# A change to a kernel

A Trainium2 kernel in raw Bass. Each change is traced through the code before it is run; then its result is given, and at the end why.

## The inputs

From the reference program:

~~~python
kernel_name = 'mk_xattn_ffn_d2_seqx_r8_9b742b'
~~~

The reference program's inputs, by name, type and shape:

~~~text
x: float32 [128, 64, 128]
ctx_1024: float32 [128, 64, 128]
mask_SxS2_ik0: int32 [64, 64]
mask_Bx1x1xS2_if1: int32 [128, 1, 1, 64]
L0_xattn_Wq: float32 [128, 128]
L0_xattn_bq: float32 [128]
L0_xattn_Wk: float32 [128, 128]
L0_xattn_bk: float32 [128]
L0_xattn_Wv: float32 [128, 128]
L0_xattn_bv: float32 [128]
L0_xattn_Wo: float32 [128, 128]
L0_xattn_bo: float32 [128]
L0_ffn_Wr: float32 [8, 128]
L0_ffn_Wqkv: float32 [8, 128, 384]
L0_ffn_Wo: float32 [8, 128, 128]
L1_xattn_sa_wq: float32 [128, 128]
L1_xattn_sa_bq: float32 [128]
L1_xattn_sa_wk: float32 [128, 128]
L1_xattn_sa_bk: float32 [128]
L1_xattn_sa_wv: float32 [128, 128]
L1_xattn_sa_bv: float32 [128]
L1_xattn_sa_wo: float32 [128, 128]
L1_xattn_sa_bo: float32 [128]
L1_xattn_ca_wq: float32 [128, 128]
L1_xattn_ca_bq: float32 [128]
L1_xattn_ca_wk: float32 [128, 128]
L1_xattn_ca_bk: float32 [128]
L1_xattn_ca_wv: float32 [128, 128]
L1_xattn_ca_bv: float32 [128]
L1_xattn_ca_wo: float32 [128, 128]
L1_xattn_ca_bo: float32 [128]
L1_xattn_ff_w1: float32 [128, 512]
L1_xattn_ff_b1: float32 [512]
L1_xattn_ff_w2: float32 [512, 128]
L1_xattn_ff_b2: float32 [128]
L1_xattn_g1: float32 [128]
L1_xattn_b1: float32 [128]
L1_xattn_g2: float32 [128]
L1_xattn_b2: float32 [128]
L1_xattn_g3: float32 [128]
L1_xattn_b3: float32 [128]
L1_ffn_router_w: float32 [16, 128]
L1_ffn_bias: float32 [16]
L1_ffn_gate_w: float32 [16, 128, 128]
L1_ffn_up_w: float32 [16, 128, 128]
L1_ffn_down_w: float32 [16, 128, 128]
L1_ffn_sh_gate_w: float32 [128, 256]
L1_ffn_sh_up_w: float32 [128, 256]
L1_ffn_sh_down_w: float32 [256, 128]
~~~

## The kernel

This version passes the check below. Parts that the changes do not touch are left out, as marked.

~~~python
from contextlib import ExitStack
import numpy as np
import concourse.bass as bass
from concourse import mybir
F32 = mybir.dt.float32
BF16 = mybir.dt.bfloat16
I32 = mybir.dt.int32
F32R = mybir.dt.float32r
ALU = mybir.AluOpType
ACT = mybir.ActivationFunctionType
AX = mybir.AxisListType
P = 128
D = 128
S = 64
# ... lines 15 to 17 left out
TILES = 4
GB = 2 * TILES
TOK = TILES * P
NG = BATCH // GB
# ... lines 22 to 27 left out
COLS = {}
_at = 0
for _n, _w in [("a0", ATTN_W), ("ident", P), ("headmask", 4), ("a1", ATTN_W), ("a2", ATTN_W),
               ("g1", D), ("b1", D), ("g2", D), ("b2", D), ("g3", D), ("b3", D), ("ff2b", D),
# ... lines 32 to 38 stand in the diff
FIRST = COLS["a1"][0]
class Signals:
    def __init__(self, nc, prefix):
        self.nc, self.prefix, self.taken = nc, prefix, []
    def __enter__(self):
        return self
    def __exit__(self, *_):
# ... lines 46 to 51 left out
class Layer:
    def __init__(self, C, a, at):
        self.a, self.at = a, at
# ... lines 55 to 70 left out
    def own(self, g):
        return g - self.at
def in_layers(eng, layers, prep, step):
    prep(0, 0, layers[0])
    last = len(layers) * NG - 1
    for n, L in enumerate(layers):
        if n == 0:
            step(L.at, 0, True, L, None, L)
        else:
            step(L.at, 0, False, L, layers[n - 1], L)
        with eng.Fori(0, NG // 2 - 1) as i:
            for s in (1, 0):
                step(i * 2 + (L.at + 2 - s), s, False, L, L, L)
        step(L.at + NG - 1, 1, False, L, L, layers[n + 1] if n + 1 < len(layers) else None)
def attention_phase(nc, ps, C, x_res, y_res, x_in, ctx_in, key_mask, run, ahead=(), setup=None):
    load_x = 0 in run
    post_norm = 0 not in run
    layers = [Layer(C, a, n * NG) for n, a in enumerate(run)]
    crossing = [L for L in layers if L.cross]
    a = run[0]
    with ExitStack() as ctx:
        def sb(name, shape, dt=F32):
            return ctx.enter_context(nc.sbuf_tensor(f"{name}{a}", shape, dt))
        sem = ctx.enter_context(Signals(nc, f"a{a}_"))
# ... lines 95 to 98 left out
        qd = sb("qd", [P, 2, TOK])
        kblk = sb("kblk", [P, 2, GB, HQ, S])
        vblk = sb("vblk", [P, 2, GB, HH, 32])
        srcT = sb("srcT", [P, TOK])
# ... lines 103 to 112 left out
        on = sb("on", [P, 2, 2, D])
        onT = sb("onT", [P, 2, 2 * P])
        if crossing:
            ctxT = sb("ctxT", [P, 2, TOK])
# ... lines 117 to 136 left out
        x_loaded = [sem(f"x_loaded{s}_") for s in (0, 1)]
        c_loaded = [sem(f"c_loaded{s}_") for s in (0, 1)]
        m_loaded = [sem(f"m_loaded{s}_") for s in (0, 1)]
# ... lines 140 to 145 left out
        xn_ready = sem("xn_ready")
# ... lines 147 to 193 left out
        def _(sp):
            def loads(g, s):
# ... lines 196 to 199 left out
                if crossing:
                    sp.dma_start(ctxT[:, s], ctx_in[:, bass.ds(g * TOK, TOK)]).then_inc(c_loaded[s], 16)
# ... lines 202 to 204 left out
            for L in crossing:
                if L.a == 0:
                    sp.dma_start(pk[:, 0:FIRST], setup["pack_in"][:, 0:FIRST]).then_inc(pack_loaded, 16)
                loads(0, 0)
                loads(1, 1)
                if L.a == 0:
                    sp.dma_start(pk[:, FIRST:PACK], setup["pack_in"][:, FIRST:PACK]).then_inc(rest_loaded, 16)
# ... lines 212 to 214 left out
                for buffer, array, loaded_ahead in ahead:
                    sp.dma_start(buffer, array).then_inc(loaded_ahead, 16)
                with sp.Fori(0, NG // 2 - 1) as i:
                    for s in (0, 1):
                        sp.wait_ge(prep_ready, nth(i * 2 + (L.at + s), NP, L.nr("v")))
                        sp.sem_inc(passed, 1)
                        if L.a == 2:
                            sp.wait_ge(kmask_bias, nth(i * 2 + s))
                            sp.sem_inc(passed, 1)
                        loads(i * 2 + (s + 2), s)
        @block.gpsimd
        def _(pool):
            def rows_of(L, g):
                return tiles_of(x_res if L.a == 0 else y_res, L.own(g))
            def inputs_of(L, g, s, two_before):
# ... lines 230 to 235 left out
                else:
# ... lines 237 to 239 left out
                    nc.gpsimd.tensor_copy(xn[:, s], rows_of(L, g)).then_inc(xn_ready, 1)
            def with_bias(L, g, s, first):
                if L.a == 1:
                    pool.wait_ge(xn_ready, nth(g))
# ... lines 244 to 252 left out
                    nc.gpsimd.tensor_tensor(sd2[:, m, :], mv2[:, m, :, 1], C["half"][:, 0:2], ALU.pow
                                            ).then_inc(std2, 1)
# ... lines 255 to 280 left out
        def _(act):
            def norm_apply(L, g, s, two_before):
# ... lines 283 to 291 left out
                last.then_inc(xn_ready, 1)
# ... lines 293 to 370 left out
        def _(dve):
            def norm_stats(L, g, s):
                if not L.pre_norm:
                    return
                if load_x:
                    dve.wait_ge(x_loaded[s], loaded(L, g, s))
                for t in range(TILES):
                    last = nc.vector.bn_stats(stats[:, t, :], tiles_of(x_res, L.own(g), t, 1))
                last.then_inc(stats_done, 1)
                dve.wait_ge(stats_done, nth(g))
                dve.sem_inc(passed, 1)
                for t in range(TILES):
                    last = nc.vector.bn_aggr(mv[:, t, :], stats[:, t, :])
                last.then_inc(moments, 1)
                dve.wait_ge(moments, nth(g))
                nc.vector.tensor_scalar(negmean[:, :], mv[:, :, 0], -1.0, None, ALU.mult)
                nc.vector.tensor_scalar(veps[:, :], mv[:, :, 1], EPS, None, ALU.add).then_inc(var_eps, 1)
# ... lines 388 to 425 left out
            def residual(L, g, s, m):
# ... lines 427 to 430 left out
                xs = xb[:, s, 2 * m:2 * m + 2, :]
                if not L.post_norm:
                    nc.vector.tensor_tensor(tiles_of(x_res, L.own(g), 2 * m, 2), pr, xs, ALU.add).then_inc(resid_done, 1)
                    return
                nc.vector.tensor_tensor(t1[:, m], pr, xs, ALU.add).then_inc(resid_done, 1)
# ... lines 436 to 539 left out
        def _(pe):
            def prep_slot(L, g, s, v, start):
# ... lines 542 to 554 left out
                if what == "xT":
                    pe.wait_ge(xn_ready, nth(g))
# ... lines 557 to 569 left out
            def scores(L, g, s, u):
# ... lines 571 to 576 left out
                if L.a == 1:
                    for hf in (0, 1):
                        for w, rows in strips:
                            for b in (0, 1):
                                nc.tensor.matmul(outs[w][64 * b:64 * b + 64, :], C["identb"][rows, hf, :],
                                                 C["qmask"][rows, hf, :].unsqueeze(1).broadcast_to((32, 2 * HQ, S)),
                                                 start=hf == 0, stop=False)
                if L.a == 2:
                    for w, rows in strips:
                        for b in (0, 1):
                            km = kmb[rows, s].rearrange("p (t b) k -> p b t k", b=2)[:, b, 2 * m:2 * m + 2]
                            nc.tensor.matmul(outs[w][64 * b:64 * b + 64, :], C["oneb"][rows, :],
                                             km.unsqueeze(2).broadcast_to((32, 2, HQ, S)), start=True, stop=False)
                for t in (0, 1):
                    for w, rows in strips:
                        for b in (0, 1):
                            n = 2 * (2 * m + t) + b
                            last = nc.tensor.matmul(outs[w][64 * b:64 * b + 64, t * HQ * S:(t + 1) * HQ * S],
                                                    qd[rows, s, n * S:(n + 1) * S],
                                                    kblk[rows, s, n].rearrange("p h k -> p (h k)"),
# ... lines 597 to 646 left out
            def step(g, s, first, of, before, after):
                for v in range(UNITS):
# ... lines 649 to 659 left out
                    if of.a == 0 and not after and v == 2:
# ... lines 661 to 665 left out
                    if after:
                        prep_slot(after, g + 1, 1 - s, v, False)
# ... lines 668 to 671 left out
                if not after:
# ... lines 673 to 696 left out
def tiles_of(t, g, k=0, n=TILES):
    return t[:, bass.ds(g * TILES + k, n), :]
def across(row, n):
    return row.unsqueeze(1).broadcast_to((P, n, D))
# ... lines 701 to 708 stand in the diff
NT = [tiles_at_most(c) for c in range(len(CHUNKS))]
# ... lines 710 to 717 stand in the diff
        def sb(name, shape, dt=F32):
            return ctx.enter_context(nc.sbuf_tensor("late_" + name, shape, dt))
        sem = ctx.enter_context(Signals(nc, "late_"))
        w1 = C["ff1"].rearrange("p (c n) -> p c n", c=F)
# ... lines 722 to 724 left out
        yT = sb("yT", [P, 2, TOK])
        hT = sb("hT", [P, F, TOK])
# ... lines 727 to 744 left out
        YB = [ps[:, i, :] for i in (4, 5)]
# ... lines 746 to 751 left out
        xnT = sb("xnT", [P, TOK])
        ex = sb("ex", [P, NG * TILES * E])
        BT = max(hi - lo for lo, hi in BATCHES) * TILES
# ... lines 755 to 770 left out
        CT = max(hi - lo for lo, hi in CHUNKS) * TILES
# ... lines 772 to 782 left out
        tid_i = sb("tid_i", [P, NTT], I32)
        is_group = sb("is_group", [P, NTT, EG])
        slot = sb("slot", [P, 2, CT])
        slot_i = sb("slot_i", [P, 2, NG * TILES], I32)
        shared = sb("shared", [P, 3, SH, D])
        s_gate_hi = sb("s_gate_hi", [P, SH, D], F32R)
        s_gate_lo = sb("s_gate_lo", [P, SH, D], F32R)
        s_up_hi = sb("s_up_hi", [P, SH, D], F32R)
        s_up_lo = sb("s_up_lo", [P, SH, D], F32R)
        raw = sb("raw", [P, 2, 2, GE, D])
        down = sb("down", [P, 2, GE, D])
        gate_hi = sb("gate_hi", [P, 2, GE, D], F32R)
        gate_lo = sb("gate_lo", [P, 2, GE, D], F32R)
        up_hi = sb("up_hi", [P, 2, GE, D], F32R)
        up_lo = sb("up_lo", [P, 2, GE, D], F32R)
        x_hi = sb("x_hi", [P, 2, TOK], F32R)
        x_lo = sb("x_lo", [P, 2, TOK], F32R)
        XR = 2
        rows = sb("rows", [P, XR, TILES, RW])
        w16 = sb("w16", [P, TILES, GE, EG])
        w4 = sb("w4", [P, 3, TILES, GE])
        sg = hT[:, 0:2]
        act_ = [hT[:, 2], hT[:, 3], yT[:, 0]]
        acc = yb
        fetched = [zb, sb("fetched1", [P, 2, TILES, D])]
# ... lines 808 to 816 left out
        summed = sem("summed")
# ... lines 818 to 831 left out
        xn_ready = sem("xn_ready")
        xT_ready = sem("xT_ready")
        xT_copied = sem("xT_copied")
# ... lines 835 to 842 left out
        sent_off = [sem(f"sent_off{c}_") for c in range(len(CHUNKS))]
        rows_loaded = [sem(f"rows_loaded{i}_") for i in range(XR)]
        w_loaded = [sem(f"w_loaded{i}_") for i in (0, 1)]
        down_loaded = [sem(f"down_loaded{i}_") for i in (0, 1)]
        w_high = sem("w_high")
        w_split = sem("w_split")
        rows_turned = sem("rows_turned")
# ... lines 850 to 852 left out
        x_split = sem("x_split")
        g_ready = sem("g_ready")
        u_ready = sem("u_ready")
        silu_done = sem("silu_done")
        act_ready = sem("act_ready")
        y_ready = sem("y_ready")
        weighed = sem("weighed")
        stored = [sem(f"stored{s}_") for s in (0, 1)]
# ... lines 861 to 877 stand in the diff
        def _(sp):
            for i, array in enumerate((gate_in, up_in, down_in)):
                sp.dma_start(shared[:, i], array[:, 0:SH, :]).then_inc(sh_loaded, 16)
            sp.wait_ge(zero_set, 1)
            for c, n in enumerate(NT):
                sp.dma_start(sent[c].rearrange("(n p t) w -> p n (t w)", p=P, t=TILES),
                             rows[:, 0].rearrange("p t w -> p (t w)").unsqueeze(1).broadcast_to((P, n, TILES * RW))
                             ).then_inc(zeroed, 16)
            def slots_of(arrays, tile):
                c = chunk_of(tile)
                at = (tile - FROM[c]) * TOK
                return arrays[c][at:at + TOK, :].rearrange("(p t) d -> p t d", t=TILES)
            def experts_of(tile):
                if tile in FROM:
                    sp.wait_ge(placing, (chunk_of(tile) + 1) * NS)
                e = sp.value_load(tid_i[0:1, tile:tile + 1], min_val=0, max_val=EG - 1)
                return bass.ds(e * GE + SH, GE)
            def load_weights(tile):
                if tile >= 2:
                    sp.wait_ge(w_split, tile)
                here = experts_of(tile)
                sp.dma_start(raw[:, tile % 2, 0], gate_in[:, here, :]).then_inc(w_loaded[tile % 2], 16)
# ... lines 900 to 906 stand in the diff
                if tile in FROM:
                    lo, hi = CHUNKS[c]
                    sp.wait_ge(sent_off[c], 16 * 2 * (hi - lo) * TILES)
# ... lines 910 to 918 stand in the diff
            for tile in (0, 1):
                load_rows(tile)
            load_weights(2)
            load_rows(2)
            for tile in range(NTT + 1):
                if tile + 3 < NTT:
                    if tile == FROM[1]:
                        load_rows(tile + 2)
                    if chunk_of(tile) == chunk_of(tile + 3):
                        load_rows(tile + 3)
                    load_weights(tile + 3)
# ... lines 930 to 947 stand in the diff
                if g >= 2:
                    pool.wait_ge(summed, g - 1)
                nc.gpsimd.tensor_tensor(yb[:, g % 2], rows_of(y_res, g), across(C["ff2b"], TILES), ALU.add
                                        ).then_inc(yb_ready, 1)
            def norm_power(g):
                s = g % 2
                pool.wait_ge(moments, nth(g))
                if g >= 2:
                    pool.wait_ge(xn_ready, g - 1)
# ... lines 957 to 964 left out
            def relu_step(g):
                s = g % 2
                pool.wait_ge(r_moments, nth(g))
                nc.gpsimd.tensor_tensor(sd[:, :], r_mv[:, :, 1], C["half"][:, 0:TILES], ALU.pow).then_inc(root_done, 1)
# ... lines 969 to 980 left out
            def split_shared():
                pool.wait_ge(w_high, 1)
                nc.gpsimd.tensor_tensor(s_gate_lo[:, :, :], shared[:, 0], s_gate_hi[:, :, :], ALU.subtract)
                nc.gpsimd.tensor_tensor(s_up_lo[:, :, :], shared[:, 1], s_up_hi[:, :, :], ALU.subtract
                                        ).then_inc(w_split, 1)
            def split_weights(tile):
                s = tile % 2
                pool.wait_ge(w_high, tile + 2)
                nc.gpsimd.tensor_tensor(gate_lo[:, s], raw[:, s, 0], gate_hi[:, s], ALU.subtract)
                nc.gpsimd.tensor_tensor(up_lo[:, s], raw[:, s, 1], up_hi[:, s], ALU.subtract).then_inc(w_split, 1)
            def send(c, at, n):
                lo, hi = CHUNKS[c]
                if at == 0:
                    pool.wait_ge(placing, (c + 1) * NS)
                    pool.wait_ge(xn_ready, hi)
                    pool.wait_ge(zeroed, 32)
                for t in range(lo * TILES + at, min(lo * TILES + at + n, hi * TILES)):
                    for j in (0, 1):
                        nc.gpsimd.indirect_dma_start(sent[c], bass.IndirectOffsetOnAxis(slot_i[:, j, t:t + 1], 0), xw[:, t, :],
                                                     None).then_inc(sent_off[c], 16)
            def fetch(g):
                s = g % 2
                if g >= 2:
                    pool.wait_ge(both_added, g - 1)
                c = 0 if g < CHUNKS[0][1] else 1
                if g == CHUNKS[c][0]:
                    for b in (0, 1):
                        pool.wait_ge(stored[b], tiles_stored(FROM[c] + NT[c], b))
                for j in (0, 1):
                    for t in range(TILES):
                        at = g * TILES + t
                        nc.gpsimd.indirect_dma_start(fetched[s][:, j, t, :], None, done[c],
                                                     bass.IndirectOffsetOnAxis(slot_i[:, j, at:at + 1], 0)
                                                     ).then_inc(fetched_here[s], 16)
            nc.gpsimd.memset(rows[:, 0], 0.0).then_inc(zero_set, 1)
            biased_rows(0)
            for g in range(NG):
# ... lines 1018 to 1036 stand in the diff
        def _(act):
            def copy_yT(g):
                act.wait_ge(yT_ready, nth(g))
                nc.scalar.copy(yT[:, g % 2], XB).then_inc(yT_copied, 1)
            def normal_rows(g):
# ... lines 1042 to 1044 left out
                for t in range(TILES):
                    at = g * TILES + t
                    last = nc.scalar.activation(xw[:, at:at + 1, 0:D], x_res[:, at:at + 1, :], ACT.Identity,
                                                bias=nmr[:, g % 2, t:t + 1], scale=rstd[:, g % 2, t:t + 1])
                last.then_inc(xn_ready, 1)
            def copy_xT(g):
                act.wait_ge(xT_ready, nth(g))
                nc.scalar.copy(xnT[:, :], XB).then_inc(xT_copied, 1)
# ... lines 1053 to 1056 left out
            def relu_step(g):
# ... lines 1058 to 1064 left out
                behind_relu(g)
            def behind_relu(g):
                if 0 <= g - 3 < NG:
                    normal_rows(g - 3)
                if 0 <= g - 4 < NG:
                    route_exp(g - 4)
                if 0 <= g - 3 < NG:
                    copy_xT(g - 3)
            def copy_counts(c):
                lo, hi = CHUNKS[c]
                n = EG * (hi - lo) * TILES
                act.wait_ge(counted, c + 1)
                if c > 0:
                    act.wait_ge(placing, c * NS)
                nc.scalar.copy(total_t[:, 0:n], TOTAL[:, 0:n])
                nc.scalar.copy(rank_s[:, 0:n], RANK[:, 0:n]).then_inc(counts_read, 1)
            def high_shared():
                act.wait_ge(sh_loaded, 48)
                nc.scalar.copy(s_gate_hi[:, :, :], shared[:, 0])
                nc.scalar.copy(s_up_hi[:, :, :], shared[:, 1]).then_inc(w_high, 1)
            def high_weights(tile):
# ... lines 1086 to 1092 stand in the diff
                act.wait_ge(rows_turned, n + 1)
                if n >= 2:
                    act.wait_ge(u_ready, jobs(n - 1))
                nc.scalar.copy(x_hi[:, n % 2], XB).then_inc(x_high, 1)
            def silu(k):
                act.wait_ge(g_ready, k + 1)
                nc.scalar.activation(sg[:, k % 2], GB_[k % 2], ACT.Silu).then_inc(silu_done, 1)
# ... lines 1100 to 1106 stand in the diff
                    act.wait_ge(weighed, k)
                for t in range(TILES):
                    last = nc.scalar.activation(acc[:, tile % 2, t:t + 1, :],
                                                YB[k % 2].rearrange("p (t d) -> p t d", d=D)[:, t:t + 1], ACT.Copy,
                                                scale=w4[:, tile % 3, t, 0:1])
                last.then_inc(weighed, 1)
            copy_yT(0)
            for g in range(NG):
# ... lines 1115 to 1144 stand in the diff
                if g >= 1:
                    pe.wait_ge(yT_copied, g)
                if g - 4 > 0:
                    pe.wait_ge(xT_copied, g - 4)
# ... lines 1149 to 1156 stand in the diff
                for t in range(TILES):
                    last = nc.tensor.transpose(XB[:, t * P:(t + 1) * P], xw[:, g * TILES + t, 0:D], ident)
                last.then_inc(xT_ready, 1)
            def logits(g):
# ... lines 1161 to 1167 stand in the diff
                                            start=True, stop=True)
                last.then_inc(logits_ready, 1)
            def count(c, seen):
                lo, hi = CHUNKS[c]
                pe.wait_ge(routing, NR * (sum(b[1] <= hi for b in BATCHES) - 1) + 17)
                pe.wait_ge(exp_done, seen)
                n = EG * (hi - lo) * TILES
                chosen = gin[:, lo * TILES:hi * TILES, :].rearrange("p t g -> p (t g)")
                nc.tensor.matmul(RANK[:, 0:n], C["tri"], chosen, start=True, stop=True)
                nc.tensor.matmul(TOTAL[:, 0:n], C["ones"], chosen, start=True, stop=True).then_inc(counted, 1)
            def relu_step(g):
# ... lines 1179 to 1185 left out
                if g >= 4:
                    logits(g - 4)
                if g >= 2:
                    pe.wait_ge(summed, g - 1)
# ... lines 1190 to 1196 left out
                if g >= 3:
                    turn_tokens(g - 3)
            def product(out, hi, lo, n):
                nc.tensor.matmul(out, hi, x_lo[:, n % 2], start=True, stop=False)
# ... lines 1201 to 1249 stand in the diff
                                                shared[:, 2, j], start=(j == 0), stop=(j == SH - 1))
                last.then_inc(y_ready, 1)
# ... lines 1252 to 1286 stand in the diff
            def add_to_x(g):
                dve.wait_ge(zb_done, nth(g))
                xs = rows_of(x_res, g)
                V.tensor_tensor(xs, zb[:, g % 2], xs, ALU.add).then_inc(x_done, 1)
            def relu_step(g):
# ... lines 1292 to 1295 left out
                V.tensor_tensor(t1[:, :, :], OUTB[g % 2].rearrange("p (t d) -> p t d", d=D), yb[:, g % 2], ALU.add
                                ).then_inc(summed, 1)
                dve.wait_ge(summed, nth(g))
# ... lines 1299 to 1305 left out
                if g >= 1:
                    add_to_x(g - 1)
                    norm_stats(g - 1)
# ... lines 1309 to 1315 left out
            def norm_stats(g):
                s = g % 2
                dve.wait_ge(x_done, nth(g))
                for t in range(TILES):
                    last = V.bn_stats(stats[:, t, :], x_res[:, g * TILES + t, :])
                last.then_inc(stats_done, 1)
                dve.wait_ge(stats_done, g + 1)
                if g >= 2:
                    dve.wait_ge(nmr_done, g - 1)
                for t in range(TILES):
                    last = V.bn_aggr(mv[:, s, t, :], stats[:, t, :])
                last.then_inc(moments, 1)
            def pairs(t, k):
                return t.rearrange("p (n c) -> p n c", c=2)[:, :, k]
            def route(b, parts):
                lo, hi = BATCHES[b]
# ... lines 1332 to 1339 left out
                def of_groups(t):
                    return t[:, 0:ne].rearrange("p (n c) -> p n c", c=GE)
# ... lines 1342 to 1392 left out
                if 3 in parts:
# ... lines 1394 to 1400 left out
                    V.tensor_tensor(of_groups(part), of_groups(biased), chosen.unsqueeze(2).broadcast_to((P, ng, GE)),
                                    ALU.mult).then_inc(routing, 1)
                if 4 in parts:
                    dve.wait_ge(routing, before(18))
                    V.tensor_tensor(of_groups(ggt), of_groups(part), not_chosen.unsqueeze(2).broadcast_to((P, ng, GE)),
# ... lines 1406 to 1430 left out
                if 7 in parts:
# ... lines 1432 to 1440 left out
                    V.scalar_tensor_tensor(xw[:, tiles, D:RW], t16(w), 2.5, a_tile(winv), ALU.mult, ALU.mult
                                           ).then_inc(routing, 1)
            def find_slots(c, parts):
                lo, hi = CHUNKS[c]
# ... lines 1445 to 1454 left out
                mine = slice(FROM[c], FROM[c] + NT[c])
                if 0 in parts:
# ... lines 1457 to 1470 left out
                    V.tensor_tensor_scan(endt[:, :], C["four_ones"], ntiles[:, :], 0.0, ALU.mult, ALU.add
# ... lines 1472 to 1475 left out
                    V.tensor_scalar(ntiles[:, :], startt[:, :], float(TOK), 0.0, ALU.mult, ALU.add
# ... lines 1477 to 1508 left out
            def low_rows(n):
                dve.wait_ge(x_high, n + 1)
                V.tensor_tensor(x_lo[:, n % 2], XB, x_hi[:, n % 2], ALU.subtract).then_inc(x_split, 1)
            def own_weights(tile):
                if tile in FROM:
                    dve.wait_ge(placing, (chunk_of(tile) + 1) * NS)
                dve.wait_ge(rows_loaded[tile % XR], 16 * (tile // XR + 1))
                if tile >= 1:
                    dve.wait_ge(w4_ready, tile)
                V.tensor_tensor(w16[:, :, :, :], rows[:, tile % XR, :, D:RW].rearrange("p t (g e) -> p t e g", g=EG),
                                is_group[:, tile].unsqueeze(1).unsqueeze(1).broadcast_to((P, TILES, GE, EG)), ALU.mult
# ... lines 1520 to 1614 stand in the diff
    NB = 2 * GT
    N = BATCH // NB
    ASCALE = float(D) ** -0.5
    with ExitStack() as ctx:
        def sb(name, shape, dt=F32):
            return ctx.enter_context(nc.sbuf_tensor("ch_" + name, shape, dt))
        sem = ctx.enter_context(Signals(nc, "ch_"))
# ... lines 1622 to 1638 left out
        count = sb("count", [P, 4 * S])
# ... lines 1640 to 1673 left out
        xn_ready = sem("xn_ready")
# ... lines 1675 to 1705 left out
        def tiles(g, k=0, n=GT):
            return x_res[:, bass.ds(g * GT + k, n), :]
# ... lines 1708 to 1720 left out
        def _(pool):
# ... lines 1722 to 1742 left out
        def _(pe):
            def transpose4(out, tiles4, width=P):
                for n, t in enumerate(tiles4):
# ... lines 1746 to 1750 left out
            def make_xT(g):
                pe.wait_ge(xn_ready, nth(g))
# ... lines 1753 to 1892 left out
        def _(act):
# ... lines 1894 to 1986 left out
        def _(dve):
# ... lines 1988 to 1999 left out
            def norm_apply(g):
# ... lines 2001 to 2006 left out
                last.then_inc(xn_ready, 1)
            def choose(g, s, part):
# ... lines 2009 to 2034 left out
                if part == 3:
# ... lines 2036 to 2038 left out
                    V.tensor_tensor_scan(count[:, :], C["resetmask"], chosen[:, :], 0.0, ALU.mult, ALU.add).then_inc(choosing, 1)
                    dve.wait_ge(choosing, nth(g, NC, 10))
                    V.tensor_tensor(slot[:, :], count[:, :], chosen[:, :], ALU.mult).then_inc(choosing, 1)
# ... lines 2042 to 2080 left out
            def add_out(g):
                for n in (0, 1):
                    dve.wait_ge(out_ready, nth(g, 2, n))
                    xs = tiles(g, 4 * n, 4)
# ... lines 2085 to 2118 left out
def build(nc, x_in, ctx_in, q_mask, key_mask, pack_in, wqkv_in, woe_in, gate_in, up_in, down_in, out):
    with ExitStack() as ctx:
        def sb(name, shape, dt=F32):
            return ctx.enter_context(nc.sbuf_tensor(name, shape, dt))
        ps = ctx.enter_context(nc.psum_tensor("ps", [P, 8, 512], F32))
        pack = sb("pack", [P, PACK])
        x_res = sb("x_res", [P, NG * TILES, D])
        C = {"pack": pack}
        for n, (at, w) in COLS.items():
# ... lines 2128 to 2133 left out
        C["half"] = sb("half", [P, 8])
# ... lines 2135 to 2148 left out
        xw = rows_in[:, :].rearrange("p (t w) -> p t w", w=RW)
# ... lines 2150 to 2153 left out
def kernel(**inputs):
# ... lines 2155 to 2158 left out
    def put(name, v, off=0):
        v = np.asarray(v, np.float32)
        v = v.reshape(v.shape[0], -1)
        at = COLS[name][0] + off
# ... lines 2163 to 2180 left out
    row = np.arange(P)
# ... lines 2182 to 2218 left out
~~~

## The check

Each version is built for the chip and then run in the instruction-level simulator with its race detector on. The run must end, and the outputs must be finite and agree with the reference within bounds. A version can fail by a data race, a semaphore race, a deadlock, NaN or inf, wrong values, a read of memory that it has not written, or a refusal by the build. The simulator fills memory that was never written with NaN and refuses most reads of bytes that still belong to an earlier tile.

## Change 1, to the kernel above

~~~diff
--- before.py
+++ after.py
@@ -32,7 +32,7 @@
                ("negmask", P), ("kiota", 64), ("resetmask", 256), ("trig", P), ("wr", 32),
                ("ff1", 4 * D), ("ff1b", 4), ("ff2", 4 * D), ("router", 16), ("rbias", 64),
                ("ereset", 384), ("glowmask", 16), ("ident4", 2 * S), ("tri", P), ("multiples", 16), ("tileno", 32),
-               ("four_ones", 4), ("treset0", 80), ("treset1", 176)]:
+               ("four_ones", 4), ("treset0", 160), ("treset1", 96)]:
     COLS[_n] = (_at, _w)
     _at += _w
 PACK = _at
@@ -701,8 +701,8 @@
 E, SH = 16, 2
 EG, GE = 4, 4
 RW = D + E
-CHUNKS = ((0, 5), (5, NG))
-BATCHES = ((0, 5), (5, 10), (10, NG))
+CHUNKS = ((0, 10), (10, NG))
+BATCHES = ((0, 4), (4, 8), (8, 10), (10, NG))
 def tiles_at_most(c):
     lo, hi = CHUNKS[c]
     return (2 * (hi - lo) * TOK + EG * (TOK - 1)) // TOK
@@ -710,8 +710,9 @@
 FROM = [0, NT[0]]
 NTT = sum(NT)
 PER_GROUP = [(hi - lo) * TILES * P // TOK for lo, hi in CHUNKS]
-ROUTE0, COUNT_AT, SLOTS0, SEND_AT, SENDS = (8, 9, 10, 11), 10, 11, 12, 3
-ROUTE1, COUNT1_AT, SLOTS1, SEND1_AT, FETCH_AT = (0, 1, 2, 3), 2, 4, 5, 15
+ROUTE_A, ROUTE_B = (7, 8, 9, 10), (11, 12, 13, 14)
+REST_AT, ROUTE_D_AT, COUNT1_AT, FIRST_SPLIT = 4, 8, 13, 8
+SLOTS1, SEND1_AT, SENDS1, FETCH_AT = 1, 2, 3, FROM[1] + 2
 def late_phase(nc, ps, C, x_res, xw, y_res, gate_in, up_in, down_in, sent, done, out):
     F = 4
     with ExitStack() as ctx:
@@ -861,17 +862,17 @@
         fetched_here = [sem(f"fetched_here{s}_") for s in (0, 1)]
         first_added = sem("first_added")
         both_added = sem("both_added")
-        row_summed = sem("row_summed")
-        out_stored = [sem(f"out_stored{s}_") for s in (0, 1)]
+        shared_added = sem("shared_added")
+        out_stored = sem("out_stored")
         block = ctx.enter_context(nc.Block())
         def rows_of(t, g):
             return t[:, g * TILES:(g + 1) * TILES]
         def chunk_of(tile):
             return 0 if tile < FROM[1] else 1
         def jobs(n):
-            return GE * n if n <= NTT else GE * NTT + SH * (n - NTT)
+            return SH * n if n <= NG else SH * NG + GE * (n - NG)
         def results(n):
-            return GE * n if n <= NTT else GE * NTT + (n - NTT)
+            return n if n <= NG else NG + GE * (n - NG)
         def tiles_stored(n, s):
             return 16 * ((n - s + 1) // 2)
         @block.sync
@@ -900,7 +901,7 @@
                 sp.dma_start(raw[:, tile % 2, 1], up_in[:, here, :]).then_inc(w_loaded[tile % 2], 16)
             def load_down(tile):
                 if tile >= 2:
-                    sp.wait_ge(y_ready, results(tile - 1))
+                    sp.wait_ge(y_ready, results(NG + tile - 1))
                 sp.dma_start(down[:, tile % 2], down_in[:, experts_of(tile), :]).then_inc(down_loaded[tile % 2], 16)
             def load_rows(tile):
                 c = chunk_of(tile)
@@ -910,9 +911,13 @@
                 if tile == 0:
                     sp.wait_ge(zeroed, 32)
                 if tile >= XR:
-                    sp.wait_ge(rows_turned, tile - XR + 1)
+                    sp.wait_ge(rows_turned, NG + tile - XR + 1)
                     sp.wait_ge(w4_ready, tile - XR + 1)
                 sp.dma_start(rows[:, tile % XR], slots_of(sent, tile)).then_inc(rows_loaded[tile % XR], 16)
+            def store_rows(g):
+                sp.wait_ge(both_added, g + 1)
+                sp.dma_start(out[g * TOK:(g + 1) * TOK, :].rearrange("(t p) d -> p t d", p=P), rows_of(x_res, g)
+                             ).then_inc(out_stored, 16)
             for tile in (0, 1):
                 load_weights(tile)
                 load_down(tile)
@@ -930,18 +935,16 @@
                 if 0 < tile and tile + 1 < NTT:
                     load_down(tile + 1)
                 if tile > 0:
-                    sp.wait_ge(weighed, results(tile))
+                    sp.wait_ge(weighed, GE * tile)
                     sp.dma_start(slots_of(done, tile - 1), acc[:, (tile - 1) % 2]).then_inc(stored[(tile - 1) % 2], 16)
                 if tile + 1 == FROM[1]:
                     load_rows(tile + 1)
                     load_rows(tile + 2)
-            for g in range(NG):
-                s = (NTT + g) % 2
-                sp.wait_ge(row_summed, g + 1)
-                sp.dma_start(out[g * TOK:(g + 1) * TOK, :].rearrange("(t p) d -> p t d", p=P), acc[:, s]
-                             ).then_inc(out_stored[s], 16)
-            for s in (0, 1):
-                sp.wait_ge(out_stored[s], 16 * (NG // 2))
+                if 0 <= tile - FETCH_AT - 2 < CHUNKS[0][1]:
+                    store_rows(tile - FETCH_AT - 2)
+            for g in range(min(NTT + 1 - FETCH_AT - 2, CHUNKS[0][1]), NG):
+                store_rows(g)
+            sp.wait_ge(out_stored, 16 * NG)
         @block.gpsimd
         def _(pool):
             def biased_rows(g):
@@ -1018,19 +1021,18 @@
                 relu_step(g)
                 if g == 2:
                     split_shared()
-                if g >= SEND_AT:
-                    send(0, SENDS * (g - SEND_AT), SENDS)
             norm_power(NG - 1)
-            send(0, SENDS * (NG - SEND_AT), 4 * NG)
+            half = (CHUNKS[0][1] - CHUNKS[0][0]) * TILES // 2
+            send(0, 0, half)
             split_weights(0)
+            send(0, half, half)
             for tile in range(NTT):
                 if tile + 1 < NTT:
                     split_weights(tile + 1)
                 if SEND1_AT <= tile < FROM[1] - 1:
-                    n = -(-(CHUNKS[1][1] - CHUNKS[1][0]) * TILES // (FROM[1] - 1 - SEND1_AT))
-                    send(1, n * (tile - SEND1_AT), n)
-                if tile >= FETCH_AT and (tile - FETCH_AT) % 2 == 0 and (tile - FETCH_AT) // 2 < CHUNKS[0][1]:
-                    fetch((tile - FETCH_AT) // 2)
+                    send(1, SENDS1 * (tile - SEND1_AT), SENDS1)
+                if 0 <= tile - FETCH_AT < CHUNKS[0][1]:
+                    fetch(tile - FETCH_AT)
             for g in range(*CHUNKS[1]):
                 fetch(g)
         @block.scalar
@@ -1086,7 +1088,7 @@
                 s = tile % 2
                 act.wait_ge(w_loaded[s], 32 * (tile // 2 + 1))
                 if tile >= 2:
-                    act.wait_ge(u_ready, jobs(tile - 1))
+                    act.wait_ge(u_ready, jobs(NG + tile - 1))
                 nc.scalar.copy(gate_hi[:, s], raw[:, s, 0])
                 nc.scalar.copy(up_hi[:, s], raw[:, s, 1]).then_inc(w_high, 1)
             def high_rows(n):
@@ -1100,7 +1102,7 @@
             def weigh_first(tile):
                 k = tile * GE
                 act.wait_ge(w4_ready, tile + 1)
-                act.wait_ge(y_ready, k + 1)
+                act.wait_ge(y_ready, NG + k + 1)
                 if tile >= 2:
                     act.wait_ge(stored[tile % 2], tiles_stored(tile - 1, tile % 2))
                 if k >= 1:
@@ -1115,30 +1117,32 @@
                 relu_step(g)
                 if g == 1:
                     high_shared()
-                if g == COUNT_AT:
+            high_rows(0)
+            for g in range(NG):
+                for j in range(SH):
+                    silu(SH * g + j)
+                    if j == 0 and g + 1 < NG:
+                        high_rows(g + 1)
+                if g == 0:
                     copy_counts(0)
-            for g in range(NG, NG + 4):
-                behind_relu(g)
-            high_weights(0)
-            high_rows(0)
+                if REST_AT <= g < REST_AT + 4:
+                    behind_relu(NG + g - REST_AT)
+                if g == FIRST_SPLIT:
+                    high_weights(0)
+                if g == COUNT1_AT:
+                    copy_counts(1)
+            high_rows(NG)
             for tile in range(NTT):
                 for e in range(GE):
-                    silu(tile * GE + e)
+                    silu(SH * NG + tile * GE + e)
                     if e == 1 and tile + 1 < NTT:
                         high_weights(tile + 1)
-                    if e == 2 and tile + 1 != FROM[1]:
-                        high_rows(tile + 1)
+                    if e == 2 and tile + 1 < NTT and tile + 1 != FROM[1]:
+                        high_rows(NG + tile + 1)
                     if e == 3:
                         weigh_first(tile)
-                if tile == COUNT1_AT:
-                    copy_counts(1)
                 if tile + 1 == FROM[1]:
-                    high_rows(tile + 1)
-            for g in range(NG):
-                for j in range(SH):
-                    silu(jobs(NTT + g) + j)
-                    if j == 0 and g + 1 < NG:
-                        high_rows(NTT + g + 1)
+                    high_rows(NG + tile + 1)
         @block.tensor
         def _(pe):
             def turn_y(g):
@@ -1149,8 +1153,10 @@
                 for t in range(TILES):
                     last = nc.tensor.transpose(XB[:, t * P:(t + 1) * P], y_res[:, g * TILES + t, :], ident)
                 last.then_inc(yT_ready, 1)
-            def turn_tokens(g):
+            def turn_tokens(g, turned=0):
                 pe.wait_ge(yT_copied, min(g + 5, NG))
+                if turned:
+                    pe.wait_ge(x_split, turned)
                 if g >= 1:
                     pe.wait_ge(xT_copied, g)
                 pe.wait_ge(xn_ready, nth(g))
@@ -1161,7 +1167,7 @@
                 pe.wait_ge(xT_copied, nth(g))
                 if g >= 1:
                     pe.wait_ge(exp_done, g)
-                if g > COUNT_AT - 4:
+                if g >= NG - 4:
                     pe.wait_ge(counts_read, 1)
                 for t in range(TILES):
                     last = nc.tensor.matmul(LOGITS[:, t * E:(t + 1) * E], xnT[:, t * P:(t + 1) * P], C["router"],
@@ -1201,49 +1207,56 @@
                 nc.tensor.matmul(out, lo, x_hi[:, n % 2], start=False, stop=False)
                 return nc.tensor.matmul(out, hi, x_hi[:, n % 2], start=False, stop=True)
             def turn_rows(n):
-                if n == 0:
-                    pe.wait_ge(xT_copied, NG)
+                if n <= REST_AT + 1:
+                    pe.wait_ge(xT_copied, NG - 3)
                 else:
+                    pe.wait_ge(xT_copied, min(NG - 3 + n - REST_AT - 1, NG))
+                if n > 0:
                     pe.wait_ge(x_split, n)
-                if n < NTT:
-                    pe.wait_ge(rows_loaded[n % XR], 16 * (n // XR + 1))
+                tile = n - NG
+                if tile < 0:
+                    pe.wait_ge(xn_ready, n + 1)
+                else:
+                    pe.wait_ge(rows_loaded[tile % XR], 16 * (tile // XR + 1))
                 for t in range(TILES):
-                    row = rows[:, n % XR, t, 0:D] if n < NTT else xw[:, (n - NTT) * TILES + t, 0:D]
+                    row = rows[:, tile % XR, t, 0:D] if tile >= 0 else xw[:, n * TILES + t, 0:D]
                     last = nc.tensor.transpose(XB[:, t * P:(t + 1) * P], row, ident)
                 last.then_inc(rows_turned, 1)
-            def products(n, k, e):
+            def products(n, e):
+                k = jobs(n) + e
+                tile = n - NG
                 if e == 0:
                     pe.wait_ge(x_split, n + 1)
-                    if n < NTT:
-                        pe.wait_ge(w_split, n + 2)
+                    pe.wait_ge(w_split, max(tile, -1) + 2)
                 if k >= 2:
                     pe.wait_ge(act_ready, k - 1)
-                if n < NTT:
-                    gh, gl, uh, ul = (w[:, n % 2, e] for w in (gate_hi, gate_lo, up_hi, up_lo))
+                if tile >= 0:
+                    gh, gl, uh, ul = (w[:, tile % 2, e] for w in (gate_hi, gate_lo, up_hi, up_lo))
                 else:
                     gh, gl, uh, ul = (w[:, e] for w in (s_gate_hi, s_gate_lo, s_up_hi, s_up_lo))
                 product(GB_[k % 2], gh, gl, n).then_inc(g_ready, 1)
                 product(UB[k % 2], uh, ul, n).then_inc(u_ready, 1)
             def expert_rows(k):
                 tile, e = k // GE, k % GE
-                pe.wait_ge(act_ready, k + 1)
+                job = SH * NG + k
+                pe.wait_ge(act_ready, job + 1)
                 if e == 0:
                     pe.wait_ge(down_loaded[tile % 2], 16 * (tile // 2 + 1))
                 if k < 2:
-                    pe.wait_ge(summed, NG)
+                    pe.wait_ge(shared_added, NG)
                 else:
                     pe.wait_ge(weighed, k - 1)
                 for t in range(TILES):
-                    last = nc.tensor.matmul(YB[k % 2][:, t * D:(t + 1) * D], act_[k % 3][:, t * P:(t + 1) * P],
+                    last = nc.tensor.matmul(YB[k % 2][:, t * D:(t + 1) * D], act_[job % 3][:, t * P:(t + 1) * P],
                                             down[:, tile % 2, e], start=True, stop=True)
                 last.then_inc(y_ready, 1)
             def shared_rows(g):
-                k = jobs(NTT + g)
+                k = SH * g
                 pe.wait_ge(act_ready, k + SH)
                 if g < 2:
-                    pe.wait_ge(weighed, GE * NTT)
+                    pe.wait_ge(summed, NG)
                 else:
-                    pe.wait_ge(row_summed, g - 1)
+                    pe.wait_ge(shared_added, g - 1)
                 for t in range(TILES):
                     for j in range(SH):
                         last = nc.tensor.matmul(YB[g % 2][:, t * D:(t + 1) * D], act_[(k + j) % 3][:, t * P:(t + 1) * P],
@@ -1252,35 +1265,36 @@
             turn_y(0)
             for g in range(NG):
                 relu_step(g)
-                if g == COUNT_AT:
-                    count(0, g - 3)
-            for g in range(NG, NG + 4):
-                logits(g - 4)
-                if g - 3 < NG:
-                    turn_tokens(g - 3)
             turn_rows(0)
+            for g in range(NG):
+                for j in range(SH):
+                    products(g, j)
+                    if j == 0 and g + 1 < NG:
+                        turn_rows(g + 1)
+                    if j == 0 and g >= 1:
+                        shared_rows(g - 1)
+                if g == 0:
+                    count(0, NG - 4)
+                if REST_AT <= g < REST_AT + 4:
+                    logits(NG - 4 + g - REST_AT)
+                    if g < REST_AT + 3:
+                        turn_tokens(NG - 3 + g - REST_AT, g + 2)
+                if g == COUNT1_AT:
+                    count(1, NG)
+            shared_rows(NG - 1)
+            turn_rows(NG)
             for tile in range(NTT):
                 for e in range(GE):
                     k = tile * GE + e
-                    products(tile, k, e)
+                    products(NG + tile, e)
                     if k >= 2:
                         expert_rows(k - 2)
-                    if e == 1 and tile + 1 != FROM[1]:
-                        turn_rows(tile + 1)
-                if tile == COUNT1_AT:
-                    count(1, NG)
+                    if e == 1 and tile + 1 < NTT and tile + 1 != FROM[1]:
+                        turn_rows(NG + tile + 1)
                 if tile + 1 == FROM[1]:
-                    turn_rows(tile + 1)
+                    turn_rows(NG + tile + 1)
             expert_rows(NTT * GE - 2)
             expert_rows(NTT * GE - 1)
-            for g in range(NG):
-                for j in range(SH):
-                    products(NTT + g, jobs(NTT + g) + j, j)
-                    if j == 0 and g + 1 < NG:
-                        turn_rows(NTT + g + 1)
-                    if j == 0 and g >= 1:
-                        shared_rows(g - 1)
-            shared_rows(NG - 1)
         @block.vector
         def _(dve):
             V = nc.vector
@@ -1520,95 +1534,89 @@
                                 ).then_inc(w4_partly, 1)
                 dve.wait_ge(w4_partly, tile + 1)
                 if tile >= 3:
-                    dve.wait_ge(weighed, results(tile - 2))
+                    dve.wait_ge(weighed, GE * (tile - 2))
                 V.tensor_reduce(w4[:, tile % 3], w16[:, :, :, :], AX.X, ALU.add).then_inc(w4_ready, 1)
-            def product(k, need):
+            def product(k):
                 dve.wait_ge(u_ready, k + 1)
                 dve.wait_ge(silu_done, k + 1)
-                if need > 0:
-                    dve.wait_ge(y_ready, need)
+                if k >= 3:
+                    dve.wait_ge(y_ready, need(k))
                 V.tensor_tensor(act_[k % 3], UB[k % 2], sg[:, k % 2], ALU.mult).then_inc(act_ready, 1)
             def weigh(k):
                 tile, e = k // GE, k % GE
                 if e == 0:
                     return
-                dve.wait_ge(y_ready, k + 1)
+                dve.wait_ge(y_ready, NG + k + 1)
                 dve.wait_ge(weighed, k)
                 y = YB[k % 2].rearrange("p (t d) -> p t d", d=D)
                 for t in range(TILES):
                     last = V.scalar_tensor_tensor(acc[:, tile % 2, t], y[:, t], w4[:, tile % 3, t, e:e + 1],
                                                   acc[:, tile % 2, t], ALU.mult, ALU.add)
                 last.then_inc(weighed, 1)
-            def add_fetched(g, rows_, after):
+            def add_shared(g):
+                dve.wait_ge(y_ready, g + 1)
+                xs = rows_of(x_res, g)
+                V.tensor_tensor(xs, YB[g % 2].rearrange("p (t d) -> p t d", d=D), xs, ALU.add).then_inc(shared_added, 1)
+            def need(k):
+                old = k - 3
+                return old // SH + 1 if old < SH * NG else NG + old - SH * NG + 1
+            def add_fetched(g):
                 s = g % 2
+                xs = rows_of(x_res, g)
                 dve.wait_ge(fetched_here[s], 16 * 2 * TILES * (g // 2 + 1))
-                if after:
-                    dve.wait_ge(*after)
-                V.tensor_tensor(rows_, rows_, fetched[s][:, 0], ALU.add).then_inc(first_added, 1)
+                dve.wait_ge(shared_added, NG)
+                V.tensor_tensor(xs, xs, fetched[s][:, 0], ALU.add).then_inc(first_added, 1)
                 dve.wait_ge(first_added, g + 1)
-                V.tensor_tensor(rows_, rows_, fetched[s][:, 1], ALU.add).then_inc(both_added, 1)
-            def shared_sum(g):
-                n = NTT + g
-                s = n % 2
-                dve.wait_ge(y_ready, results(n + 1))
-                if g < 2:
-                    dve.wait_ge(stored[s], tiles_stored(NTT, s))
-                else:
-                    dve.wait_ge(out_stored[s], 16 * (g // 2))
-                y = YB[g % 2].rearrange("p (t d) -> p t d", d=D)
-                if g < CHUNKS[0][1]:
-                    dve.wait_ge(both_added, CHUNKS[0][1])
-                    V.tensor_tensor(acc[:, s], y, rows_of(x_res, g), ALU.add).then_inc(row_summed, 1)
-                else:
-                    add_fetched(g, rows_of(x_res, g), None)
-                    dve.wait_ge(both_added, g + 1)
-                    V.tensor_tensor(acc[:, s], y, rows_of(x_res, g), ALU.add).then_inc(row_summed, 1)
+                V.tensor_tensor(xs, xs, fetched[s][:, 1], ALU.add).then_inc(both_added, 1)
             for g in range(NG):
                 relu_step(g)
-                for i, at in enumerate(ROUTE0):
-                    if g == at:
+                for i in range(4):
+                    if g == ROUTE_A[i]:
                         route(0, (2 * i, 2 * i + 1))
-                if g == SLOTS0:
+                    if g == ROUTE_B[i]:
+                        route(1, (2 * i, 2 * i + 1))
+                if g == NG - 2:
+                    route(2, (0, 1, 2, 3))
+            low_rows(0)
+            for g in range(NG):
+                for j in range(SH):
+                    product(SH * g + j)
+                    if j == 0 and g + 1 < NG:
+                        low_rows(g + 1)
+                if g == 0:
+                    route(2, (4, 5, 6, 7))
                     find_slots(0, (0, 1, 2))
-            add_to_x(NG - 1)
-            norm_stats(NG - 1)
-            route(1, range(8))
-            low_rows(0)
+                if g == 1:
+                    add_to_x(NG - 1)
+                    norm_stats(NG - 1)
+                if g >= 1:
+                    add_shared(g - 1)
+                if ROUTE_D_AT <= g < ROUTE_D_AT + 8:
+                    route(3, (g - ROUTE_D_AT,))
+            add_shared(NG - 1)
+            low_rows(NG)
             own_weights(0)
             for tile in range(NTT):
                 for e in range(GE):
                     k = tile * GE + e
                     if k >= 3:
                         weigh(k - 3)
-                    product(k, k - 2)
-                    if e == 2 and tile + 1 != FROM[1]:
-                        low_rows(tile + 1)
+                    product(SH * NG + k)
+                    if e == 2 and tile + 1 < NTT and tile + 1 != FROM[1]:
+                        low_rows(NG + tile + 1)
                     if e == 0 and tile + 1 < NTT and tile + 1 != FROM[1]:
                         own_weights(tile + 1)
-                    for i, at in enumerate(ROUTE1):
-                        if e == 1 and tile == at:
-                            route(2, (2 * i, 2 * i + 1))
                 if tile == SLOTS1:
                     find_slots(1, (0, 1, 2))
                 if tile + 1 == FROM[1]:
-                    low_rows(tile + 1)
+                    low_rows(NG + tile + 1)
                     own_weights(tile + 1)
-                if tile > FETCH_AT and (tile - FETCH_AT) % 2 == 0 and (tile - FETCH_AT) // 2 <= CHUNKS[0][1]:
-                    g = (tile - FETCH_AT) // 2 - 1
-                    add_fetched(g, rows_of(x_res, g), None)
+                if 0 <= tile - FETCH_AT - 1 < CHUNKS[0][1]:
+                    add_fetched(tile - FETCH_AT - 1)
             for k in range(GE * NTT - 3, GE * NTT):
                 weigh(k)
-            for g in range(NG):
-                for j in range(SH):
-                    k = jobs(NTT + g) + j
-                    old = k - 3
-                    need = old + 1 if old < GE * NTT else results(NTT + (old - GE * NTT) // SH + 1)
-                    product(k, need)
-                    if j == 0 and g + 1 < NG:
-                        low_rows(NTT + g + 1)
-                if g >= 1:
-                    shared_sum(g - 1)
-            shared_sum(NG - 1)
+            for g in range(min(NTT - FETCH_AT - 1, CHUNKS[0][1]), NG):
+                add_fetched(g)
 def choice_phase(nc, ps, C, x_res, wqkv, woe, w_loaded):
     E, KC = 8, 8
     GT = 8
~~~

### Trace

1. Hunks in order.
- Pack columns: `treset0` 80→160, `treset1` 176→96.
- `CHUNKS`, `BATCHES`: routing split moves from group 5 to group 10, with four batches. This alters NT, FROM and CT.
- Schedule constants: ROUTE_A/B, REST_AT, ROUTE_D_AT, COUNT1_AT, FIRST_SPLIT, SLOTS1, SEND1_AT, SENDS1, FETCH_AT.
- Semaphores: `shared_added` is new, `out_stored` becomes single, `row_summed` goes. `jobs` and `results` now count the shared experts first.
- sync: offset waits, and `store_rows` from `x_res`.
- gpsimd: send in halves, one fetch per tile.
- scalar: shared loop first, the rest of `behind_relu` inside it.
- tensor: `turn_tokens`, `turn_rows`, `products`, `expert_rows`, `shared_rows` on XB, GB_, UB, YB and act_.
- vector: `need`, `add_shared`, `add_fetched`, and spread routes.

2. Sizes. Old 176 = (NG-5)·16 gives NG=16. New widths are 10·16=160 and 6·16=96. NT = (10240+2044)//512 = 23 and (6144+2044)//512 = 15, so NTT=38 as before and FROM[1]=23. The largest batch is 6 groups, 6·4·16=384, the `ereset` width. Largest chunk count n is 160 against 176 before. CT falls from 44 to 40. Pack total is unchanged. The host fill of `treset` is left out.

3. Does routing have its inputs? ROUTE_A at 7 needs groups 0..3. ACT `behind_relu(7)` runs `route_exp(3)`, fed by `logits(3)` in PE step 7, which precedes that step's later waits. ROUTE_B at 11 needs exp of group 7, made in step 11. Batch 2 (8,9) starts at g=14; exp 9 comes in step 13. Route 1 ends with parts 6,7 at g=14 before route 2 begins. Route 3 starts at g=8, and `behind_relu(19)` at g=7 gives `route_exp(15)`. All are available.

4. Can `count(0, 12)` hang? It waits for routing `NR*2+17`. Part 3 of route 2, at relu step 14, supplies that, and `exp_done` 12 comes from `route_exp(11)` in step 15. ACT reaches `copy_counts(0)` after silu(1), and DVE reaches `find_slots(0)` after product(1). `logits(12)` waits `counts_read` 1, so the counts are copied before those logits. `count(1, NG)` at g=13 needs `3*NR+17`; route 3 part 3 runs at DVE g=11. `copy_counts(1)` waits `placing` NS, met at g=0. Closed.

5. XB has two kinds of use. `turn_rows(0)` waits `xT_copied` 13, which is `copy_xT(12)` in ACT step 15. At g=4 PE runs `turn_rows(5)`, `logits(12)`, then `turn_tokens(13, 6)`, which waits `x_split` 6, the sixth split of XB. At g=5 `turn_rows(6)` waits `xT_copied` 14. At g=6 the pair is 15 and `turn_tokens(15, 8)`. At g=7 `turn_rows(8)` waits 16. ACT at g=4 runs `normal_rows(13)`, `route_exp(12)`, `copy_xT(13)`. No overwrite and no cycle.

6. Does Pool block the tail? `norm_power(15)` waits `moments` 16 (DVE g=1) and `xn_ready` 14 (ACT g=4). Neither needs a later Pool instruction: `norm_stats(15)` wants `nmr_done` 14. ACT needs the group-15 result only at g=6. Then `send(0,0,20)`, `split_weights(0)` waiting `w_high` 2 from ACT g=8, and `send(0,20,20)` covers 20..39. ACT g=8 waits for weights that sync loads once `placing` reaches NS. `sent_off[0]` totals 16·2·40=1280, the value awaited.

7. Shared jobs. PE g: `products(g,0)` waits `w_split` 1; `shared_rows(g-1)` waits `act_ready` 2g. DVE product(2g+1) has old=2g-2, so need=g, which is `shared_rows(g-1)`, issued earlier by PE. Product(2g) needs g-1. `act_[k%3]` is therefore read before reuse. `products` waits `act_ready` k-1, covering UB and, through silu_done, GB_ and sg. `x_hi` waits `jobs(n-1)`, exactly the jobs through n-2.

8. First use after the relu stage: hT backs sg and two act_ slots, yT[:,0] the third. The PE relu matmuls that read them precede the matmuls incrementing `g_ready` and `u_ready`; the Trainium skill's TensorE page says MATMULs start and complete in program order. YB: `shared_rows` with g<2 waits `summed` 16; then `shared_added` g-1; `expert_rows` with k<2 waits `shared_added` 16. Banks are handed over in order.

9. Does `add_shared(g)` overwrite `x_res` before `normal_rows(g)` reads it? DVE waits `y_ready` g+1; PE earlier waited `xn_ready` n+1 in `turn_rows(g)`. For g=13 that is 14, ACT g=4. The chain closes it, including group 15.

10. Routed tiles. Job = 32+k. At k=0,1,2 need gives 15,16,16; at k=3 it gives 17, `expert_rows(0)`, issued at PE k=2. `load_down(2)` waits results(17)=20, tile 0 complete. `weigh_first` and `weigh` wait NG+k+1. `own_weights(3)` waits `weighed` 4, so w4 slot 0 is free. The last `turn_rows` is guarded by tile+1<NTT.

11. Chunk border. At sync tile 20 `load_weights(23)` needs `placing` 2NS; `find_slots(1)` runs at DVE tile 1. Pool sends three token tiles per tile from tile 2, done by tile 9; later ranges are empty. At sync tile 22 `load_rows(23)` follows `weighed` 88, which DVE reaches at tile 22 e=2, before its `low_rows(39)`. `sent_off[1]` awaits 768=16·2·24. `load_rows(24)` needs rows_turned 39 and w4_ready 23, both available.

12. Fetch and store. FETCH_AT=25: Pool tile 25 runs `fetch(0)`, waiting stores 12·16 and 11·16, complete after sync tile 23. `weigh_first(24)` waits `stored[0]` 192, so no later store can fill that count. DVE adds group g at tile 26+g; sync stores it at tile 27+g after `both_added` g+1. A middle trip, g=5: fetch at 30 waits both_added 4, made at DVE tile 29. Groups 10..15 are fetched after all 38 stores, added after the last weigh, and stored after loop end. `out_stored` is awaited only at its total of 256. zb reuse follows DVE's last read through weighed and stored.

13. Route 3 runs one part per call, where earlier calls held at least two. A Python local set only under an even part and used under an odd one would stop the build. Most of `route` is left out; `if 3 in parts:`, `if 4 in parts:` and `if 7 in parts:` stand as separate blocks, but the other bodies cannot be settled.

14. Every traced wait has a reachable producer, and every reused buffer a wait covering its last reader. The riskiest access is XB between token and row transposes at g=4..7, closed by `pe.wait_ge(x_split, turned)` and the `min(NG - 3 + n - REST_AT - 1, NG)` wait. Remaining doubt lies in the omitted `route` and `treset` lines. The forecast is a pass.

Verdict before the run: it passes the check (chance of passing: 83 in 100).

### Result

The version passed the check. It also gave the right result on a Trainium2 chip.

## Why change 1 passed

A near version failed with a data race:

~~~text
RaceCondition: Single-core race (core 0)
WRITE(late_rows) without proper synchronization with prior op READ(late_rows) which is PE instruction #9639, but this WRITE is only synchronized with PE instructions through #9632. The current op is SDMA packets on HWDGE queue of SP (qSPDynamicHW) engines 0,1,2,3,4,5,6,7,8,9,10,11,12,13,14,15 (#88 on engine 0).
Prior Instruction I-13728 :  PE Matmult wait:S[late_rows_loaded1_]>=16 out=[dt.float32@ps_set+3072:[[4096, 128], [1, 128]]] in=[dt.float32@pack_set+643:[[5637, 128], [1, 128]], dt.float32@late_rows_set+576:[[1152, 128], [1, 128]]] start_tensor_calc=True stop_tensor_calc=True is_transpose=True tile_size=(128, 128) tile_position=(0, 0) 
[cut]
~~~

From that version to this one (the hunks that bear on the fault; 9 others are left out):

~~~diff
--- before.py
+++ after.py
@@ -912,5 +912,5 @@
                     sp.wait_ge(zeroed, 32)
                 if tile >= XR:
-                    sp.wait_ge(rows_turned, tile - XR + 1)
+                    sp.wait_ge(rows_turned, NG + tile - XR + 1)
                     sp.wait_ge(w4_ready, tile - XR + 1)
                 sp.dma_start(rows[:, tile % XR], slots_of(sent, tile)).then_inc(rows_loaded[tile % XR], 16)
~~~

The weakest place is the reuse of `rows`. Its semaphore `rows_turned` now counts sixteen shared turns before any routed one. The kept line is `sp.wait_ge(rows_turned, NG + tile - XR + 1)`. For `load_rows(3)` it asks for 18, which is the completion of `turn_rows(17)`, the transposes of tile 1 in slot 1.

The near version asked for 2, which the second shared turn, reading `xw`, already gives. Its other wait, `w4_ready` 2, orders, of the slot's two readers, only the vector read made by `own_weights(1)`. That read comes at tile 0, e = 0, while PE issues `turn_rows(17)` after e = 1.

The message fits. The prior read is a PE transpose of `late_rows` at offset 576, which is 4·144, so slot 1, t = 0. It waits `late_rows_loaded1_` for 16, so it is tile 1. The writer is an SP-queue DMA ordered with PE only through #9632, not #9639. That DMA is likely `load_rows(3)`, since the message does not print its operands.

The deciding rule is a count in the code: the waits ahead of a slot's reload must cover the last reader of the slot on each engine that reads it.

The `min(...)` bounds were not reached in the near run. Without `min`, the last store loop would start at `NTT + 1 - FETCH_AT - 2`, which is 12, so groups 10 and 11 would be skipped and `out_stored` would stop short of 256 (not run).

The trace in hindsight. The forecast was right. Steps 7 and 10 to 12 decided it, by recounting the waits under the new order of jobs. Step 11 has the right value 39 for `load_rows(24)`, but asks only whether it can be met, not whether it protects slot 0. It never runs `load_rows(2)` or `load_rows(3)`, and step 14 names XB as riskiest, so the place that broke nearby is only partly covered. Step 4 rests on left-out `routing` increments. Step 13 left the odd parts of `route` open and step 2 the host fill of `treset`. The result settles both doubts: the build accepts single parts and the values agree.

To carry over. When a stage is moved ahead of another that shares its counting semaphore, recompute each wait on that semaphore for the first reuse of each slot, and check that the count names the last reader there and not only that it can be reached.
